# Two-layer directional conv scan: group-norm statistics moved to ScalarE, with the drain, hand-over, first load and final residual rescheduled

A Trainium2 kernel in Tile, reviewed for correctness before it was run.

## The reference

~~~python
import numpy as np
import jax
import jax.numpy as jnp
def _softmax(x, axis=-1):
    return jax.nn.softmax(x, axis=axis)
def _gelu(x):
    return jax.nn.gelu(x, approximate=True)
def _silu(x):
    return jax.nn.silu(x)
def _sigmoid(x):
    return jax.nn.sigmoid(x)
def _layernorm(x, axis=-1, eps=1e-5):
    m = jnp.mean(x, axis=axis, keepdims=True)
    v = jnp.var(x, axis=axis, keepdims=True)
    return (x - m) / jnp.sqrt(v + eps)
def _scatter_add(tgt, idx, src, axis=0):
    return tgt.at[idx].add(src)
def _segment_sum(src, seg, n):
    return jax.ops.segment_sum(src, seg, n)
kernel_name = 'mk_conv_preact_d2_conv_nchw48_bc757a'
def setup_inputs(seed: int = 0):
    np.random.seed(seed)
    _w = jnp.asarray
    def _rec_inputs():
        import jax
        import jax.numpy as jnp
        _gk = jax.random.key(seed)
        x = -0.0004039 + 1 * jax.random.normal(jax.random.fold_in(_gk, 1), (32, 48, 64, 128), jnp.float32)
        return x
    x = _rec_inputs()
    def _L0_conv_setup():
        import jax, jax.numpy as jnp
        import numpy as np
        B, C, H, W = (32, 48, 64, 128)
        K = 5
        def _conv1d(x, w, b):
            y = jax.lax.conv_general_dilated(x, w, window_strides=(1,), padding=[(2, 2)], dimension_numbers=('NCH', 'OIH', 'NCH'))
            return y + b[None, :, None]
        key = jax.random.key(seed)
        ks = jax.random.split(key, 7)
        s = 0.02
        return {'x': jax.random.normal(ks[0], (B, C, H, W), dtype=jnp.float32), 'down_w': jax.random.normal(ks[1], (C, C, K), dtype=jnp.float32) * s, 'down_b': jax.random.normal(ks[2], (C,), dtype=jnp.float32) * s, 'right_w': jax.random.normal(ks[3], (C, C, K), dtype=jnp.float32) * s, 'right_b': jax.random.normal(ks[4], (C,), dtype=jnp.float32) * s, 'left_w': jax.random.normal(ks[5], (C, C, K), dtype=jnp.float32) * s, 'left_b': jax.random.normal(ks[6], (C,), dtype=jnp.float32) * s}
    _L0_conv_all = _L0_conv_setup()
    _L0_conv_in = {k: v for k, v in _L0_conv_all.items() if k in ('down_w', 'down_b', 'right_w', 'right_b', 'left_w', 'left_b', )}
    del _L0_conv_all
    def _L1_conv_setup():
        import jax, jax.numpy as jnp
        import numpy as np
        B, C, H, W = (32, 48, 64, 128)
        K = 5
        def _conv1d(x, w, b):
            y = jax.lax.conv_general_dilated(x, w, window_strides=(1,), padding=[(2, 2)], dimension_numbers=('NCH', 'OIH', 'NCH'))
            return y + b[None, :, None]
        key = jax.random.key(seed)
        ks = jax.random.split(key, 7)
        s = 0.02
        return {'x': jax.random.normal(ks[0], (B, C, H, W), dtype=jnp.float32), 'down_w': jax.random.normal(ks[1], (C, C, K), dtype=jnp.float32) * s, 'down_b': jax.random.normal(ks[2], (C,), dtype=jnp.float32) * s, 'right_w': jax.random.normal(ks[3], (C, C, K), dtype=jnp.float32) * s, 'right_b': jax.random.normal(ks[4], (C,), dtype=jnp.float32) * s, 'left_w': jax.random.normal(ks[5], (C, C, K), dtype=jnp.float32) * s, 'left_b': jax.random.normal(ks[6], (C,), dtype=jnp.float32) * s}
    _L1_conv_all = _L1_conv_setup()
    _L1_conv_in = {k: v for k, v in _L1_conv_all.items() if k in ('down_w', 'down_b', 'right_w', 'right_b', 'left_w', 'left_b', )}
    del _L1_conv_all
    return {
        "x": x,
        "L0_conv_down_w": _L0_conv_in["down_w"],
        "L0_conv_down_b": _L0_conv_in["down_b"],
        "L0_conv_right_w": _L0_conv_in["right_w"],
        "L0_conv_right_b": _L0_conv_in["right_b"],
        "L0_conv_left_w": _L0_conv_in["left_w"],
        "L0_conv_left_b": _L0_conv_in["left_b"],
        "L1_conv_down_w": _L1_conv_in["down_w"],
        "L1_conv_down_b": _L1_conv_in["down_b"],
        "L1_conv_right_w": _L1_conv_in["right_w"],
        "L1_conv_right_b": _L1_conv_in["right_b"],
        "L1_conv_left_w": _L1_conv_in["left_w"],
        "L1_conv_left_b": _L1_conv_in["left_b"],
    }
def reference(x, L0_conv_down_w, L0_conv_down_b, L0_conv_right_w, L0_conv_right_b, L0_conv_left_w, L0_conv_left_b, L1_conv_down_w, L1_conv_down_b, L1_conv_right_w, L1_conv_right_b, L1_conv_left_w, L1_conv_left_b):
    import jax
    import jax.numpy as jnp
    def _L0_conv_ref(x, down_w, down_b, right_w, right_b, left_w, left_b):
        import jax, jax.numpy as jnp
        import numpy as np
        B, C, H, W = (32, 48, 64, 128)
        K = 5
        def _conv1d(x, w, b):
            y = jax.lax.conv_general_dilated(x, w, window_strides=(1,), padding=[(2, 2)], dimension_numbers=('NCH', 'OIH', 'NCH'))
            return y + b[None, :, None]
        Bb, Cc, Hh, Ww = x.shape
        def step(w, b):
            def f(carry, inp):
                nxt = inp + _conv1d(carry, w, b)
                return (nxt, nxt)
            return f
        xs = jnp.moveaxis(x, 2, 0)
        d0 = xs[0]
        _, d_rest = jax.lax.scan(step(down_w, down_b), d0, xs[1:])
        D = jnp.concatenate([d0[None], d_rest], 0)
        seq = jnp.concatenate([D[Hh - 3::-1], D[Hh - 1:Hh]], 0)
        u0 = D[Hh - 1]
        _, u_rest = jax.lax.scan(step(down_w, down_b), u0, seq)
        U = jnp.concatenate([u0[None], u_rest], 0)[::-1]
        ws = jnp.moveaxis(jnp.moveaxis(U, 0, 2), 3, 0)
        r0 = ws[0]
        _, r_rest = jax.lax.scan(step(right_w, right_b), r0, ws[1:])
        R = jnp.concatenate([r0[None], r_rest], 0)
        l0 = R[Ww - 1]
        _, l_rest = jax.lax.scan(step(left_w, left_b), l0, R[Ww - 2::-1])
        L = jnp.concatenate([l0[None], l_rest], 0)[::-1]
        return jnp.moveaxis(L, 0, 3)
    def _L1_conv_ref(x, down_w, down_b, right_w, right_b, left_w, left_b):
        import jax, jax.numpy as jnp
        import numpy as np
        B, C, H, W = (32, 48, 64, 128)
        K = 5
        def _conv1d(x, w, b):
            y = jax.lax.conv_general_dilated(x, w, window_strides=(1,), padding=[(2, 2)], dimension_numbers=('NCH', 'OIH', 'NCH'))
            return y + b[None, :, None]
        Bb, Cc, Hh, Ww = x.shape
        def step(w, b):
            def f(carry, inp):
                nxt = inp + _conv1d(carry, w, b)
                return (nxt, nxt)
            return f
        xs = jnp.moveaxis(x, 2, 0)
        d0 = xs[0]
        _, d_rest = jax.lax.scan(step(down_w, down_b), d0, xs[1:])
        D = jnp.concatenate([d0[None], d_rest], 0)
        seq = jnp.concatenate([D[Hh - 3::-1], D[Hh - 1:Hh]], 0)
        u0 = D[Hh - 1]
        _, u_rest = jax.lax.scan(step(down_w, down_b), u0, seq)
        U = jnp.concatenate([u0[None], u_rest], 0)[::-1]
        ws = jnp.moveaxis(jnp.moveaxis(U, 0, 2), 3, 0)
        r0 = ws[0]
        _, r_rest = jax.lax.scan(step(right_w, right_b), r0, ws[1:])
        R = jnp.concatenate([r0[None], r_rest], 0)
        l0 = R[Ww - 1]
        _, l_rest = jax.lax.scan(step(left_w, left_b), l0, R[Ww - 2::-1])
        L = jnp.concatenate([l0[None], l_rest], 0)[::-1]
        return jnp.moveaxis(L, 0, 3)
    def _gn(v, G=16, eps=1e-5):
        B_, C_, H_, W_ = v.shape
        g = v.reshape(B_, G, C_ // G, H_, W_)
        m = jnp.mean(g, axis=(2, 3, 4), keepdims=True)
        s = jnp.var(g, axis=(2, 3, 4), keepdims=True)
        return ((g - m) / jnp.sqrt(s + eps)).reshape(v.shape)
    def _ln_c(v, eps=1e-6):
        m = jnp.mean(v, axis=1, keepdims=True)
        s = jnp.var(v, axis=1, keepdims=True)
        return (v - m) / jnp.sqrt(s + eps)
    def _ln_t(v, eps=1e-5):
        m = jnp.mean(v, axis=-1, keepdims=True)
        s = jnp.var(v, axis=-1, keepdims=True)
        return (v - m) / jnp.sqrt(s + eps)
    def _to_tokens(v):
        B_, C_, H_, W_ = v.shape
        return v.reshape(B_, C_, H_ * W_).transpose(0, 2, 1)
    def _from_tokens(t, like):
        B_, C_, H_, W_ = like.shape
        return t.transpose(0, 2, 1).reshape(B_, C_, H_, W_)
    x = x + _L0_conv_ref(_gn(x), L0_conv_down_w, L0_conv_down_b, L0_conv_right_w, L0_conv_right_b, L0_conv_left_w, L0_conv_left_b)
    x = x + _L1_conv_ref(_gn(x), L1_conv_down_w, L1_conv_down_b, L1_conv_right_w, L1_conv_right_b, L1_conv_left_w, L1_conv_left_b)
    return x
~~~

## The kernel before

This version passed the check below.

~~~python
from contextlib import ExitStack
import concourse.bass as bass
import concourse.tile as tile
from concourse import mybir
from concourse._compat import with_exitstack
F32 = mybir.dt.float32
AF = mybir.ActivationFunctionType
ALU = mybir.AluOpType
C = 48
ODD = 64
P = ODD + C
TAPS = 5
GROUPS = 16
GN_EPS = 1e-5
SIDES = (slice(0, C), slice(ODD, ODD + C))
GB = 8
HB = GB // 2
E8 = 8
FULL = 128
NG = E8 * C // FULL
SHIFT = 20
CH = 2
RB = 8
DOWN, RIGHT, LEFT = range(3)
LOADS = tuple(slice(a, b) for a, b in ((0, 4), (4, 12), (12, 20))) + tuple(
    slice(a, min(a + 8, 64)) for a in range(20, 64, 8)
)
EARLY = 3
PRODUCTS = (
    (0, 0, 0),
    (0, 1, 0),
    (1, 0, 0),
    (1, 1, 0),
    (2, 0, -1),
    (2, 1, 0),
    (1, 2, 0),
    (0, 2, 1),
    (2, 2, 0),
)
def pieces():
    for e in range(E8):
        lo = C * e
        while lo < C * (e + 1):
            hi = min(C * (e + 1), (lo // FULL + 1) * FULL)
            yield e, lo - C * e, hi - C * e, lo // FULL, lo % FULL
            lo = hi
PIECES = tuple(pieces())
@with_exitstack
def kernel_body(
    ctx: ExitStack,
    tc: tile.TileContext,
    x: bass.AP,
    w: bass.AP,
    bias: bass.AP,
    mask: bass.AP,
    out: bass.AP,
):
    nc = tc.nc
    B, _, H, W = x.shape
    HP = H // 2
    NK = W // E8
    N = NK * GB
    ROW = NG * N
    PAIR = W * GB
    NGRP = B // GB
    NCH = HP // CH
    cpool = ctx.enter_context(tc.tile_pool(name="cpool", bufs=1))
    stat_pool = ctx.enter_context(tc.tile_pool(name="stat", bufs=2))
    dram = ctx.enter_context(tc.tile_pool(name="dram", bufs=1, space=bass.MemoryType.DRAM))
    ps_row = ctx.enter_context(
        tc.tile_pool(name="ps_row", bufs=1, space=bass.MemoryType.PSUM)
    )
    ps_col = ctx.enter_context(
        tc.tile_pool(name="ps_col", bufs=2, space=bass.MemoryType.PSUM)
    )
    ps_stat = ctx.enter_context(
        tc.tile_pool(name="ps_stat", bufs=1, space=bass.MemoryType.PSUM)
    )
    def const(shape, name):
        return cpool.tile(shape, F32, tag=name, name=name)
    arena = const([FULL, SHIFT * ROW + HP * PAIR], "arena")
    wd = const([FULL, len(PRODUCTS), FULL], "wd")
    wc = const([P, 2, 3, P], "wc")
    bd = const([FULL, 2, NG], "bd")
    bc = const([P, 2, 3], "bc")
    mask_sb = const([P, P], "mask_sb")
    maskp = const([P, NG, FULL], "maskp")
    last = const([FULL, ROW], "last")
    nats = [const([P, CH, PAIR], f"nat{i}") for i in range(2)]
    perms = [const([P, CH, PAIR], f"perm{i}") for i in range(2)]
    stages = [
        [dram.tile([H, C, PAIR], F32, tag=f"{k}{g}", name=f"{k}{g}") for g in range(NGRP)]
        for k in ("xin", "mid")
    ]
    rows = arena[:, 0 : H * ROW].rearrange("p (h o n) -> p h o n", h=H, o=NG)
    cols = arena[0:P, SHIFT * ROW :].rearrange(
        "p (q e k b) -> p q e k b", q=HP, e=E8, k=NK
    )
    nc.gpsimd.memset(arena[32:64], 0.0)
    for t in nats + perms:
        nc.vector.memset(t[32:64], 0.0)
    nc.vector.memset(wd, 0.0)
    nc.scalar.dma_start(mask_sb, mask)
    nc.scalar.dma_start(bc, bias)
    for e, c0, c1, o, p0 in PIECES:
        nc.scalar.dma_start(bd[p0 : p0 + c1 - c0, :, o], bias[c0:c1, :, DOWN])
        nc.scalar.dma_start(maskp[:, o, p0 : p0 + c1 - c0], mask[:, c0:c1])
    def load_row_weights(layer: int, eng):
        for eo, a0, a1, o, m0 in PIECES:
            for k in range(TAPS):
                shift, ei = divmod(eo + k - TAPS // 2, E8)
                d, si = divmod(k, 2)
                for e, c0, c1, i, p0 in PIECES:
                    if e == ei:
                        eng.dma_start(
                            wd[
                                p0 : p0 + c1 - c0,
                                PRODUCTS.index((i, o, shift)),
                                m0 : m0 + a1 - a0,
                            ],
                            w[SIDES[si], layer, DOWN, d, SIDES[0]][c0:c1, a0:a1],
                        )
    def load_col_weights(layer: int, eng):
        eng.dma_start(wc, w[:, layer, RIGHT : LEFT + 1])
    def stat_tile(n, name, key):
        return stat_pool.tile([P, n], F32, tag=name, name=f"{name}_{key}")
    def collect(st, j: int, t, key: str):
        for b in range(GB):
            nc.vector.bn_stats(st[:, b, j, :], t[:, b])
    def scaling(st, key: str):
        mv = stat_tile(2 * GB, "mv", key).rearrange("p (b k) -> p b k", k=2)
        for b in range(GB):
            nc.vector.bn_aggr(mv[:, b], st[:, b].rearrange("p j k -> p (j k)"))
        ps = ps_stat.tile([FULL, NG + 1, 2 * GB], F32, tag="ps_stat", name=f"ps_{key}")
        nc.tensor.matmul(ps[0:P, NG, 0:GB], mask_sb, mv[:, :, 0], start=True, stop=True)
        pair = stat_tile(2 * GB, "pair", key)
        nc.vector.tensor_copy(pair[:, 0:GB], mv[:, :, 0])
        dev = stat_tile(GB, "dev", key)
        nc.vector.tensor_tensor(dev, mv[:, :, 0], ps[0:P, NG, 0:GB], ALU.subtract)
        sq = stat_tile(GB, "sq", key)
        nc.vector.tensor_tensor(sq, dev, dev, ALU.mult)
        nc.vector.tensor_tensor(pair[:, GB:], sq, mv[:, :, 1], ALU.add)
        for o in range(NG):
            nc.tensor.matmul(ps[:, o], maskp[:, o], pair, start=True, stop=True)
        def small(name, bufs=None):
            t = stat_pool.tile(
                [FULL, NG * GB], F32, tag=name, name=f"{name}_{key}", bufs=bufs
            )
            return t.rearrange("p (o b) -> p o b", o=NG)
        var = small("var")
        nc.vector.tensor_scalar(var, ps[:, 0:NG, GB:], GN_EPS, None, ALU.add)
        mean = small("mean")
        nc.vector.tensor_copy(mean, ps[:, 0:NG, 0:GB])
        std = small("std")
        nc.scalar.activation(std, var, AF.Sqrt)
        r0 = small("r0")
        nc.vector.reciprocal(r0, std)
        t0 = small("t0")
        nc.vector.tensor_tensor(t0, var, r0, ALU.mult)
        t1 = small("t1")
        nc.vector.tensor_tensor(t1, t0, r0, ALU.mult)
        t2 = small("t2")
        nc.vector.tensor_scalar(t2, t1, -0.5, 1.5, ALU.mult, ALU.add)
        scale = small("scale", 2 * NGRP)
        nc.vector.tensor_tensor(scale, r0, t2, ALU.mult)
        offset = small("offset", 2 * NGRP)
        nc.vector.scalar_tensor_tensor(offset, mean, -1.0, scale, ALU.mult, ALU.mult)
        return scale, offset
    def prepare(g: int):
        st = stat_pool.tile([P, GB, NCH, 6], F32, tag="st", name=f"st_x{g}", bufs=1)
        for j in range(NCH):
            nat, perm = nats[j % 2], perms[j % 2]
            h0 = 2 * CH * j
            nat = nat.rearrange("p r n -> p (r n)").rearrange("p (b n) -> p b n", b=GB)
            for s in range(2):
                h = h0 + s * CH
                nc.sync.dma_start(
                    nat[SIDES[s]],
                    x[g * GB : (g + 1) * GB, :, h : h + CH].rearrange(
                        "b c h w -> c b (h w)"
                    ),
                )
            collect(st, j, nat, f"x{g}_{j}")
            nat = nat.rearrange("p b (r k e) -> p r e k b", r=CH, e=E8)
            perm5 = perm.rearrange("p r (e k b) -> p r e k b", e=E8, k=NK)
            for r in range(CH):
                nc.gpsimd.tensor_copy(perm5[:, r], nat[:, r])
            for s in range(2):
                h = h0 + s * CH
                nc.sync.dma_start(
                    stages[0][g][h : h + CH].rearrange("h c n -> c h n"), perm[SIDES[s]]
                )
            yield
        return scaling(st, f"x{g}")
    def fetch(layer: int, g: int, j: int, scale, offset):
        hs = LOADS[j]
        src = stages[layer][g][hs].rearrange("h c (e n) -> e c h n", e=E8)
        for e, c0, c1, o, p0 in PIECES:
            nc.sync.dma_start(rows[p0 : p0 + c1 - c0, hs, o], src[e][c0:c1])
        view = rows[:, hs].rearrange("p h o (k b) -> p o b h k", b=GB)
        for o in range(NG):
            for b in range(GB):
                nc.scalar.activation(
                    view[:, o, b],
                    view[:, o, b],
                    AF.Identity,
                    bias=offset[:, o, b : b + 1],
                    scale=scale[:, o, b : b + 1],
                )
    def hand_over(j: int):
        qs = slice(RB // 2 * j, RB // 2 * (j + 1))
        for r in range(2):
            src = rows[:, RB * j : RB * (j + 1)].rearrange("p (q r) o n -> r o p q n", r=2)
            dst = cols[SIDES[r], qs].rearrange("p q e k b -> e p q (k b)")
            for e, c0, c1, o, p0 in PIECES:
                nc.sync.dma_start(dst[e][c0:c1], src[r, o][p0 : p0 + c1 - c0])
    def residual(layer: int, g: int, q: int, i: int, st):
        nat, perm = nats[i % 2], perms[i % 2]
        src = stages[layer][g].rearrange("(q r) c n -> r c q n", r=2)
        for r in range(2):
            nc.sync.dma_start(nat[SIDES[r]], src[r, :, q : q + CH])
        res = cols[:, q : q + CH].rearrange("p q e k b -> p q (e k b)")
        if layer == 0:
            nc.gpsimd.tensor_tensor(res, res, nat, ALU.add)
            dst = stages[1][g].rearrange("(q r) c n -> r c q n", r=2)
            for r in range(2):
                nc.sync.dma_start(dst[r, :, q : q + CH], res[SIDES[r]])
            collect(
                st,
                i,
                cols[:, q : q + CH].rearrange("p q e k b -> p b (q e k)"),
                f"m{g}_{i}",
            )
        else:
            for t in range(CH):
                nc.gpsimd.tensor_tensor(
                    perm[:, t].rearrange("p (b k e) -> p b k e", b=GB, k=NK),
                    cols[:, q + t].rearrange("p e k b -> p b k e"),
                    nat[:, t].rearrange("p (e k b) -> p b k e", e=E8, k=NK),
                    ALU.add,
                )
                for r in range(2):
                    nc.sync.dma_start(
                        out[g * GB : (g + 1) * GB, :, 2 * (q + t) + r].rearrange(
                            "b c w -> c b w"
                        ),
                        perm[SIDES[r], t].rearrange("p (b w) -> p b w", b=GB),
                    )
    def row_step(layer: int, key: str, prev, inp, dst):
        ps = [
            ps_row.tile([FULL, N], F32, tag=f"row{o}", name=f"row{o}_{key}")
            for o in range(NG)
        ]
        left = [sum(1 for p in PRODUCTS if p[1] == o) for o in range(NG)]
        seen = [0] * NG
        for n, (i, o, s) in enumerate(PRODUCTS):
            seen[o] += 1
            a, b = max(0, -s) * GB, N - max(0, s) * GB
            nc.tensor.matmul(
                ps[o][:, a:b],
                wd[:, n],
                prev[:, i, a + s * GB : b + s * GB],
                start=seen[o] == 1,
                stop=seen[o] == left[o],
            )
            if seen[o] == left[o]:
                nc.vector.scalar_tensor_tensor(
                    dst[:, o], ps[o], bd[:, layer, o : o + 1], inp[:, o], ALU.add, ALU.add
                )
    def col_step(layer: int, way: int, half: int, key: str, v0: int, v1: int):
        def col(v):
            k, e = divmod(v, E8)
            return cols[:, :, e, k, half * HB : (half + 1) * HB]
        prev, dst = col(v0), col(v1)
        ps = ps_col.tile([P, HP, HB], F32, tag=f"col{half}", name=f"col_{key}")
        wt = wc[:, way - RIGHT]
        nc.tensor.matmul(ps, wt[:, 1], prev, start=True, stop=False)
        nc.tensor.matmul(
            ps[:, 1:HP], wt[:, 0], prev[:, 0 : HP - 1], start=False, stop=False
        )
        nc.tensor.matmul(
            ps[:, 0 : HP - 1], wt[:, 2], prev[:, 1:HP], start=False, stop=True
        )
        nc.vector.scalar_tensor_tensor(
            dst, ps, bc[:, layer, way : way + 1], dst, ALU.add, ALU.add
        )
    passes = [(layer, g) for layer in range(2) for g in range(NGRP)]
    coeffs = {}
    mid_stats = {}
    def drive(gen, key):
        coeffs[key] = yield from gen
    def drain(n: int):
        layer, g = passes[n]
        st = None
        if layer == 0:
            st = stat_pool.tile([P, GB, NCH, 6], F32, tag="st", name=f"st_m{g}", bufs=1)
        first = (H - SHIFT) * ROW // (CH * PAIR) + 1
        order = list(range(first)) + list(range(NCH - 1, first - 1, -1))
        loads = list(range(EARLY, len(LOADS))) if n + 1 < len(passes) else []
        for i, j in enumerate(order):
            residual(layer, g, CH * j, i, st)
            free = SHIFT + (i + 1) * CH * PAIR // ROW
            while loads and (i >= first or LOADS[loads[0]].stop <= free):
                fetch(*passes[n + 1], loads.pop(0), *coeffs[passes[n + 1]])
            yield
        if layer == 0:
            coeffs[1, g] = scaling(st, f"m{g}")
    def scans(n: int):
        layer, g = passes[n]
        key = f"{layer}{g}"
        for h in range(1, H):
            row_step(layer, f"{key}d{h}", rows[:, h - 1], rows[:, h], rows[:, h])
            yield "down", h
        nc.gpsimd.tensor_copy(last, rows[:, H - 1].rearrange("p o n -> p (o n)"))
        end = last.rearrange("p (o n) -> p o n", o=NG)
        for h in range(H - 2, -1, -1):
            row_step(
                layer, f"{key}u{h}", rows[:, h + 1], rows[:, h - 1] if h else end, rows[:, h]
            )
            if h % RB == 0:
                hand_over(h // RB)
            yield "up", h
        for v in range(1, W):
            for half in range(2):
                col_step(layer, RIGHT, half, f"{key}r{v}{half}", v - 1, v)
            yield "right", v
        for v in range(W - 2, -1, -1):
            for half in range(2):
                col_step(layer, LEFT, half, f"{key}l{v}{half}", v + 1, v)
            yield "left", v
    load_row_weights(0, nc.scalar)
    load_col_weights(0, nc.scalar)
    for _ in drive(prepare(0), (0, 0)):
        pass
    for j in range(len(LOADS)):
        fetch(0, 0, j, *coeffs[0, 0])
    for n, (layer, g) in enumerate(passes):
        nxt = passes[n + 1] if n + 1 < len(passes) else None
        left_over = drain(n - 1) if n else None
        ahead = None
        if nxt and nxt[0] == 0:
            ahead = drive(prepare(nxt[1]), nxt)
        for stage, i in scans(n):
            if stage in ("down", "up") and left_over:
                t = i if stage == "down" else 2 * H - 2 - i
                due = t % 2 == 0 if t <= 18 else t % 6 == 0
                if due and next(left_over, "end") == "end":
                    left_over = None
            if stage == "right":
                if ahead and i % 7 == 0 and next(ahead, "end") == "end":
                    ahead = None
                if i == 1 and nxt and nxt[0] != layer:
                    load_row_weights(nxt[0], nc.sync)
            if stage == "left" and nxt and i % 32 == 31 and i < 96:
                fetch(*nxt, 2 - i // 32, *coeffs[nxt])
        if nxt and nxt[0] != layer:
            load_col_weights(nxt[0], nc.sync)
    for _ in drain(len(passes) - 1):
        pass
_WAYS = ("down", "right", "left")
def _weights(np, inputs):
    w = np.zeros((P, 2, 3, 3, P), np.float32)
    b = np.zeros((P, 2, 3), np.float32)
    for layer in range(2):
        for way, name in enumerate(_WAYS):
            taps = np.asarray(inputs[f"L{layer}_conv_{name}_w"]).transpose(2, 1, 0)
            bias = np.asarray(inputs[f"L{layer}_conv_{name}_b"])
            for so in range(2):
                b[SIDES[so], layer, way] = bias
                for si in range(2):
                    for d in range(3):
                        k = 2 * (d - 1) + si - so + TAPS // 2
                        if 0 <= k < TAPS:
                            w[SIDES[si], layer, way, d, SIDES[so]] = taps[k]
    return w, b
def _group_mask(np):
    group = np.full(P, -1)
    for s in SIDES:
        group[s] = np.arange(C) // (C // GROUPS)
    same = (group[:, None] == group[None, :]) & (group[:, None] >= 0)
    return np.where(same, np.float32(GROUPS / (2 * C)), np.float32(0))
def kernel(**inputs):
    import numpy as np
    import concourse.bacc as bacc
    from concourse.bass_utils import run_bass_kernel_spmd
    x = np.ascontiguousarray(inputs["x"])
    w, b = _weights(np, inputs)
    arrays = {"in_x": x, "in_w": w, "in_b": b, "in_mask": _group_mask(np)}
    nc = bacc.Bacc("TRN2", target_bir_lowering=False, num_devices=1)
    args = [
        nc.dram_tensor(name, a.shape, mybir.dt.from_np(a.dtype), kind="ExternalInput").ap()
        for name, a in arrays.items()
    ]
    args.append(nc.dram_tensor("out_0", x.shape, F32, kind="ExternalOutput").ap())
    with tile.TileContext(nc) as tc:
        kernel_body(tc, *args)
    r = run_bass_kernel_spmd(nc, [arrays], core_ids=[0])
    return r.results[0]["out_0"]
~~~

## The change

The change takes the group-norm statistics off VectorE, which the row and column scans need. ScalarE computes sums and squared deviations with `accum_out`, in `input_moments` for every batch group but the first and in `result_moments` for every group, and `scaling` combines the parts. The first `prepare` uses free parts of the arena as extra load buffers, and the last row hand-overs are split smaller. The final pass emits its residual in four column quarters, three of them while the left scan is still running, and row loads move to the scalar DMA queue.

~~~diff
--- before.py
+++ after.py
@@ -25,8 +25,9 @@
 LOADS = tuple(slice(a, b) for a, b in ((0, 4), (4, 12), (12, 20))) + tuple(
     slice(a, min(a + 8, 64)) for a in range(20, 64, 8)
 )
 EARLY = 3
+SPLITS = {4: 8, 2: 4, 0: 2}
 PRODUCTS = (
     (0, 0, 0),
     (0, 1, 0),
     (1, 0, 0),
@@ -95,9 +96,9 @@
     rows = arena[:, 0 : H * ROW].rearrange("p (h o n) -> p h o n", h=H, o=NG)
     cols = arena[0:P, SHIFT * ROW :].rearrange(
         "p (q e k b) -> p q e k b", q=HP, e=E8, k=NK
     )
-    nc.gpsimd.memset(arena[32:64], 0.0)
+    nc.gpsimd.memset(arena[32:64, H * ROW + 7 * CH * PAIR :], 0.0)
     for t in nats + perms:
         nc.vector.memset(t[32:64], 0.0)
     nc.vector.memset(wd, 0.0)
     nc.scalar.dma_start(mask_sb, mask)
@@ -123,24 +124,61 @@
     def load_col_weights(layer: int, eng):
         eng.dma_start(wc, w[:, layer, RIGHT : LEFT + 1])
     def stat_tile(n, name, key):
         return stat_pool.tile([P, n], F32, tag=name, name=f"{name}_{key}")
-    def collect(st, j: int, t, key: str):
-        for b in range(GB):
-            nc.vector.bn_stats(st[:, b, j, :], t[:, b])
-    def scaling(st, key: str):
-        mv = stat_tile(2 * GB, "mv", key).rearrange("p (b k) -> p b k", k=2)
-        for b in range(GB):
-            nc.vector.bn_aggr(mv[:, b], st[:, b].rearrange("p j k -> p (j k)"))
+    class Moments:
+        def __init__(self, parts: int, n: int, key: str):
+            self.T, self.n, self.key = parts, n, key
+            mean = stat_tile(GB * parts, f"mean{parts}", key)
+            dev2 = stat_tile(GB * parts, f"dev2{parts}", key)
+            self.mean = mean.rearrange("p (b t) -> p b t", t=parts)
+            self.dev2 = dev2.rearrange("p (b t) -> p b t", t=parts)
+    def collect(mo, t: int, views, key: str):
+        bs = slice(min(views), max(views) + 1)
+        for b, view in views.items():
+            nc.scalar.activation(
+                view, view, AF.Identity, accum_out=mo.mean[:, b, t : t + 1]
+            )
+        neg = stat_tile(GB, "neg", key)
+        nc.gpsimd.tensor_scalar(neg[:, bs], mo.mean[:, bs, t], -1.0 / mo.n, None, ALU.mult)
+        nc.gpsimd.tensor_scalar(
+            mo.mean[:, bs, t], mo.mean[:, bs, t], 1.0 / mo.n, None, ALU.mult
+        )
+        for b, view in views.items():
+            nc.scalar.activation(
+                view,
+                view,
+                AF.Square,
+                bias=neg[:, b : b + 1],
+                accum_out=mo.dev2[:, b, t : t + 1],
+            )
+    def scaling(mo):
+        key, T = mo.key, mo.T
         ps = ps_stat.tile([FULL, NG + 1, 2 * GB], F32, tag="ps_stat", name=f"ps_{key}")
-        nc.tensor.matmul(ps[0:P, NG, 0:GB], mask_sb, mv[:, :, 0], start=True, stop=True)
         pair = stat_tile(2 * GB, "pair", key)
-        nc.vector.tensor_copy(pair[:, 0:GB], mv[:, :, 0])
-        dev = stat_tile(GB, "dev", key)
-        nc.vector.tensor_tensor(dev, mv[:, :, 0], ps[0:P, NG, 0:GB], ALU.subtract)
-        sq = stat_tile(GB, "sq", key)
+        if T > 1:
+            total = stat_tile(GB, "total", key)
+            nc.vector.tensor_reduce(total, mo.mean, mybir.AxisListType.X, ALU.add)
+            nc.vector.tensor_scalar(pair[:, 0:GB], total, 1.0 / T, None, ALU.mult)
+        else:
+            nc.vector.tensor_copy(pair[:, 0:GB], mo.mean[:, :, 0])
+        nc.tensor.matmul(ps[0:P, NG, 0:GB], mask_sb, pair[:, 0:GB], start=True, stop=True)
+        mean_p = stat_tile(GB, "mean_p", key)
+        nc.vector.tensor_copy(mean_p, ps[0:P, NG, 0:GB])
+        dev = stat_tile(GB * T, f"dev{T}", key).rearrange("p (b t) -> p b t", t=T)
+        nc.vector.tensor_tensor(
+            dev, mo.mean, mean_p.unsqueeze(2).to_broadcast([P, GB, T]), ALU.subtract
+        )
+        sq = stat_tile(GB * T, f"sq{T}", key).rearrange("p (b t) -> p b t", t=T)
         nc.vector.tensor_tensor(sq, dev, dev, ALU.mult)
-        nc.vector.tensor_tensor(pair[:, GB:], sq, mv[:, :, 1], ALU.add)
+        all_sq = stat_tile(GB * T, f"all{T}", key).rearrange("p (b t) -> p b t", t=T)
+        nc.vector.scalar_tensor_tensor(all_sq, mo.dev2, 1.0 / mo.n, sq, ALU.mult, ALU.add)
+        if T > 1:
+            total2 = stat_tile(GB, "total2", key)
+            nc.vector.tensor_reduce(total2, all_sq, mybir.AxisListType.X, ALU.add)
+            nc.vector.tensor_scalar(pair[:, GB:], total2, 1.0 / T, None, ALU.mult)
+        else:
+            nc.vector.tensor_copy(pair[:, GB:], all_sq[:, :, 0])
         for o in range(NG):
             nc.tensor.matmul(ps[:, o], maskp[:, o], pair, start=True, stop=True)
         def small(name, bufs=None):
             t = stat_pool.tile(
@@ -165,12 +203,43 @@
         nc.vector.tensor_tensor(scale, r0, t2, ALU.mult)
         offset = small("offset", 2 * NGRP)
         nc.vector.scalar_tensor_tensor(offset, mean, -1.0, scale, ALU.mult, ALU.mult)
         return scale, offset
+    def input_moments(g: int):
+        parts, n = 2, H * W // 4
+        mo = Moments(parts, n, f"x{g}")
+        coeffs[0, g] = mo
+        for b in range(GB):
+            for t in range(parts):
+                tile_ = perms[t].rearrange("p r n -> p (r n)")
+                flat = x[g * GB + b].rearrange("c (s t h) w -> s t c (h w)", s=2, t=parts)
+                for s in range(2):
+                    nc.sync.dma_start(tile_[SIDES[s]], flat[s, t])
+                collect(mo, t, {b: tile_}, f"x{g}_{b}{t}")
+                yield
+        coeffs[0, g] = scaling(mo)
+    def result_moments(g: int):
+        mo = Moments(NCH, W * CH, f"m{g}")
+        src = stages[1][g].rearrange("(q r) c n -> r c q n", r=2)
+        for j in range(NCH):
+            t = perms[j % 2]
+            for r in range(2):
+                nc.sync.dma_start(t[SIDES[r]], src[r, :, CH * j : CH * (j + 1)])
+            view = t.rearrange("p q (n b) -> p b (q n)", b=GB)
+            collect(mo, j, {b: view[:, b] for b in range(GB)}, f"m{g}_{j}")
+            yield
+        coeffs[1, g] = scaling(mo)
     def prepare(g: int):
-        st = stat_pool.tile([P, GB, NCH, 6], F32, tag="st", name=f"st_x{g}", bufs=1)
+        first = g == 0
+        if first:
+            st = cpool.tile([P, GB, NCH, 6], F32, tag="st", name="st")
         for j in range(NCH):
             nat, perm = nats[j % 2], perms[j % 2]
+            if first and j >= 2:
+                at = H * ROW + CH * PAIR * (j - 2 if j < 9 else j - 16)
+                nat = arena[0:P, at : at + CH * PAIR].rearrange("p (r n) -> p r n", r=CH)
+                eng = nc.vector if j % 2 else nc.gpsimd
+                eng.memset(nat[32:64], 0.0)
             h0 = 2 * CH * j
             nat = nat.rearrange("p r n -> p (r n)").rearrange("p (b n) -> p b n", b=GB)
             for s in range(2):
                 h = h0 + s * CH
@@ -179,9 +248,11 @@
                     x[g * GB : (g + 1) * GB, :, h : h + CH].rearrange(
                         "b c h w -> c b (h w)"
                     ),
                 )
-            collect(st, j, nat, f"x{g}_{j}")
+            if first:
+                for b in range(GB):
+                    nc.vector.bn_stats(st[:, b, j, :], nat[:, b])
             nat = nat.rearrange("p b (r k e) -> p r e k b", r=CH, e=E8)
             perm5 = perm.rearrange("p r (e k b) -> p r e k b", e=E8, k=NK)
             for r in range(CH):
                 nc.gpsimd.tensor_copy(perm5[:, r], nat[:, r])
@@ -190,14 +261,21 @@
                 nc.sync.dma_start(
                     stages[0][g][h : h + CH].rearrange("h c n -> c h n"), perm[SIDES[s]]
                 )
             yield
-        return scaling(st, f"x{g}")
+        if first:
+            mo = Moments(1, 1, "x0")
+            mv = stat_tile(2 * GB, "mv", "x0").rearrange("p (b k) -> p b k", k=2)
+            for b in range(GB):
+                nc.vector.bn_aggr(mv[:, b], st[:, b].rearrange("p j k -> p (j k)"))
+            nc.vector.tensor_copy(mo.mean[:, :, 0], mv[:, :, 0])
+            nc.vector.tensor_copy(mo.dev2[:, :, 0], mv[:, :, 1])
+            coeffs[0, 0] = scaling(mo)
     def fetch(layer: int, g: int, j: int, scale, offset):
         hs = LOADS[j]
         src = stages[layer][g][hs].rearrange("h c (e n) -> e c h n", e=E8)
         for e, c0, c1, o, p0 in PIECES:
-            nc.sync.dma_start(rows[p0 : p0 + c1 - c0, hs, o], src[e][c0:c1])
+            nc.scalar.dma_start(rows[p0 : p0 + c1 - c0, hs, o], src[e][c0:c1])
         view = rows[:, hs].rearrange("p h o (k b) -> p o b h k", b=GB)
         for o in range(NG):
             for b in range(GB):
                 nc.scalar.activation(
@@ -206,32 +284,27 @@
                     AF.Identity,
                     bias=offset[:, o, b : b + 1],
                     scale=scale[:, o, b : b + 1],
                 )
-    def hand_over(j: int):
-        qs = slice(RB // 2 * j, RB // 2 * (j + 1))
+    def hand_over(h0: int, h1: int):
+        qs = slice(h0 // 2, h1 // 2)
         for r in range(2):
-            src = rows[:, RB * j : RB * (j + 1)].rearrange("p (q r) o n -> r o p q n", r=2)
+            eng = nc.scalar if r and h1 <= RB else nc.sync
+            src = rows[:, h0:h1].rearrange("p (q r) o n -> r o p q n", r=2)
             dst = cols[SIDES[r], qs].rearrange("p q e k b -> e p q (k b)")
             for e, c0, c1, o, p0 in PIECES:
-                nc.sync.dma_start(dst[e][c0:c1], src[r, o][p0 : p0 + c1 - c0])
-    def residual(layer: int, g: int, q: int, i: int, st):
+                eng.dma_start(dst[e][c0:c1], src[r, o][p0 : p0 + c1 - c0])
+    def residual(layer: int, g: int, q: int, i: int):
         nat, perm = nats[i % 2], perms[i % 2]
         src = stages[layer][g].rearrange("(q r) c n -> r c q n", r=2)
         for r in range(2):
             nc.sync.dma_start(nat[SIDES[r]], src[r, :, q : q + CH])
-        res = cols[:, q : q + CH].rearrange("p q e k b -> p q (e k b)")
         if layer == 0:
-            nc.gpsimd.tensor_tensor(res, res, nat, ALU.add)
+            res = cols[:, q : q + CH].rearrange("p q e k b -> p q (e k b)")
+            nc.gpsimd.tensor_tensor(nat, res, nat, ALU.add)
             dst = stages[1][g].rearrange("(q r) c n -> r c q n", r=2)
             for r in range(2):
-                nc.sync.dma_start(dst[r, :, q : q + CH], res[SIDES[r]])
-            collect(
-                st,
-                i,
-                cols[:, q : q + CH].rearrange("p q e k b -> p b (q e k)"),
-                f"m{g}_{i}",
-            )
+                nc.sync.dma_start(dst[r, :, q : q + CH], nat[SIDES[r]])
         else:
             for t in range(CH):
                 nc.gpsimd.tensor_tensor(
                     perm[:, t].rearrange("p (b k e) -> p b k e", b=GB, k=NK),
@@ -245,8 +318,46 @@
                             "b c w -> c b w"
                         ),
                         perm[SIDES[r], t].rearrange("p (b w) -> p b w", b=GB),
                     )
+    def last_residual(g: int, part: int):
+        kn = NK // 4
+        ks = slice(part * kn, (part + 1) * kn)
+        nq = 4 * CH
+        for i, q in enumerate(range(0, HP, nq)):
+            nat, perm = nats[i % 2], perms[i % 2]
+            nat = nat.rearrange("p r n -> p (r n)").rearrange(
+                "p (q e n) -> p q e n", q=nq, e=E8
+            )
+            perm = perm.rearrange("p r n -> p (r n)").rearrange("p (q n) -> p q n", q=nq)
+            for t in range(nq):
+                for r in range(2):
+                    nc.sync.dma_start(
+                        nat[SIDES[r], t],
+                        stages[1][g][2 * (q + t) + r].rearrange(
+                            "c (e k b) -> c e k b", e=E8, k=NK
+                        )[:, :, ks],
+                    )
+            for t in range(nq):
+                eng = nc.vector if part == 0 and t % 3 else nc.gpsimd
+                eng.tensor_tensor(
+                    perm[:, t].rearrange("p (b k e) -> p b k e", b=GB, k=kn),
+                    cols[:, q + t, :, ks].rearrange("p e k b -> p b k e"),
+                    nat[:, t].rearrange("p e (k b) -> p b k e", k=kn),
+                    ALU.add,
+                )
+                for r in range(2):
+                    dma = nc.scalar if part == 0 and r else nc.sync
+                    dma.dma_start(
+                        out[
+                            g * GB : (g + 1) * GB,
+                            :,
+                            2 * (q + t) + r,
+                            part * kn * E8 : (part + 1) * kn * E8,
+                        ].rearrange("b c w -> c b w"),
+                        perm[SIDES[r], t].rearrange("p (b w) -> p b w", b=GB),
+                    )
+            yield
     def row_step(layer: int, key: str, prev, inp, dst):
         ps = [
             ps_row.tile([FULL, N], F32, tag=f"row{o}", name=f"row{o}_{key}")
             for o in range(NG)
@@ -285,27 +396,20 @@
             dst, ps, bc[:, layer, way : way + 1], dst, ALU.add, ALU.add
         )
     passes = [(layer, g) for layer in range(2) for g in range(NGRP)]
     coeffs = {}
-    mid_stats = {}
-    def drive(gen, key):
-        coeffs[key] = yield from gen
     def drain(n: int):
         layer, g = passes[n]
-        st = None
-        if layer == 0:
-            st = stat_pool.tile([P, GB, NCH, 6], F32, tag="st", name=f"st_m{g}", bufs=1)
+        nxt = passes[n + 1]
         first = (H - SHIFT) * ROW // (CH * PAIR) + 1
         order = list(range(first)) + list(range(NCH - 1, first - 1, -1))
-        loads = list(range(EARLY, len(LOADS))) if n + 1 < len(passes) else []
+        loads = list(range(EARLY, len(LOADS)))
         for i, j in enumerate(order):
-            residual(layer, g, CH * j, i, st)
+            residual(layer, g, CH * j, i)
             free = SHIFT + (i + 1) * CH * PAIR // ROW
             while loads and (i >= first or LOADS[loads[0]].stop <= free):
-                fetch(*passes[n + 1], loads.pop(0), *coeffs[passes[n + 1]])
+                fetch(*nxt, loads.pop(0), *coeffs[nxt])
             yield
-        if layer == 0:
-            coeffs[1, g] = scaling(st, f"m{g}")
     def scans(n: int):
         layer, g = passes[n]
         key = f"{layer}{g}"
         for h in range(1, H):
@@ -316,10 +420,12 @@
         for h in range(H - 2, -1, -1):
             row_step(
                 layer, f"{key}u{h}", rows[:, h + 1], rows[:, h - 1] if h else end, rows[:, h]
             )
-            if h % RB == 0:
-                hand_over(h // RB)
+            if h % RB == 0 and h:
+                hand_over(h, h + RB)
+            elif h in SPLITS:
+                hand_over(h, SPLITS[h])
             yield "up", h
         for v in range(1, W):
             for half in range(2):
                 col_step(layer, RIGHT, half, f"{key}r{v}{half}", v - 1, v)
@@ -329,35 +435,65 @@
                 col_step(layer, LEFT, half, f"{key}l{v}{half}", v + 1, v)
             yield "left", v
     load_row_weights(0, nc.scalar)
     load_col_weights(0, nc.scalar)
-    for _ in drive(prepare(0), (0, 0)):
+    for _ in prepare(0):
         pass
     for j in range(len(LOADS)):
         fetch(0, 0, j, *coeffs[0, 0])
+    def advance(gens, name):
+        if name in gens and next(gens[name], "end") == "end":
+            del gens[name]
+    side = {}
     for n, (layer, g) in enumerate(passes):
         nxt = passes[n + 1] if n + 1 < len(passes) else None
-        left_over = drain(n - 1) if n else None
-        ahead = None
+        if n:
+            side["drain"] = drain(n - 1)
         if nxt and nxt[0] == 0:
-            ahead = drive(prepare(nxt[1]), nxt)
+            side["moments"] = input_moments(nxt[1])
+        elif n == NGRP - 1:
+            side["moments"] = result_moments(0)
         for stage, i in scans(n):
-            if stage in ("down", "up") and left_over:
+            if stage in ("down", "up"):
                 t = i if stage == "down" else 2 * H - 2 - i
-                due = t % 2 == 0 if t <= 18 else t % 6 == 0
-                if due and next(left_over, "end") == "end":
-                    left_over = None
+                if (t % 3 == 0) if t <= 27 else t % 6 == 0:
+                    advance(side, "drain")
+                if t % 7 == 1:
+                    advance(side, "moments")
             if stage == "right":
-                if ahead and i % 7 == 0 and next(ahead, "end") == "end":
-                    ahead = None
-                if i == 1 and nxt and nxt[0] != layer:
-                    load_row_weights(nxt[0], nc.sync)
-            if stage == "left" and nxt and i % 32 == 31 and i < 96:
-                fetch(*nxt, 2 - i // 32, *coeffs[nxt])
+                if i == 1:
+                    while "drain" in side:
+                        advance(side, "drain")
+                    while "moments" in side:
+                        advance(side, "moments")
+                    if nxt and nxt[0] == 0:
+                        side["prepare"] = prepare(nxt[1])
+                    if NGRP - 1 <= n < 2 * NGRP - 2:
+                        side["moments"] = result_moments(n + 2 - NGRP)
+                    if nxt and nxt[0] != layer:
+                        load_row_weights(nxt[0], nc.sync)
+                if i % 7 == 0:
+                    advance(side, "prepare")
+                if i % 15 == 0:
+                    advance(side, "moments")
+            if stage == "left":
+                if i == W - 2:
+                    while "prepare" in side:
+                        advance(side, "prepare")
+                if nxt and i % 32 == 31 and i < 96:
+                    fetch(*nxt, 2 - i // 32, *coeffs[nxt])
+                if i % 15 == 0:
+                    advance(side, "moments")
+                if not nxt and i % 32 == 0:
+                    side["last"] = last_residual(g, i // 32)
+                if not nxt and i % 8 == 0:
+                    advance(side, "last")
+        while "moments" in side:
+            advance(side, "moments")
+        while "last" in side:
+            advance(side, "last")
         if nxt and nxt[0] != layer:
             load_col_weights(nxt[0], nc.sync)
-    for _ in drain(len(passes) - 1):
-        pass
 _WAYS = ("down", "right", "left")
 def _weights(np, inputs):
     w = np.zeros((P, 2, 3, 3, P), np.float32)
     b = np.zeros((P, 2, 3), np.float32)
~~~

## The check

The check is the build for the chip, then a run in the instruction-level simulator with its race detector on. The run must end, and the outputs must be finite and agree with the reference within bounds. The ways it can end:

A. it passes
B. a data race: two accesses to the same memory (SBUF, PSUM or DRAM) that nothing orders, a PSUM bank conflict among them
C. a semaphore race: a wait that different increments can meet, or an increment or clear that is not ordered with a wait and can change what the wait sees
D. deadlock or hang: instructions wait on each other for ever, whether the build finds the cycle, the simulator stops, or the run times out
E. NaN or inf turns up in an output or on the way
F. wrong values: finite, but they differ from the reference by more than the check allows
G. a read of memory that was never written or still holds another tile's data, or an access out of bounds
H. the build refuses the kernel: no space, an operand or instruction that the hardware rules do not allow, or a check of the builder such as low-precision accumulation
I. the chip stops the program with an error

## The review, before the run

**SBUF space (least trusted).** Bytes per partition, with one region per tag and `bufs` slots in each:
- `arena` has 7680 + 32768 = 40448 floats, or 161792 B. `nats` and `perms` take 32768 B.
- `wd` takes 4608, `wc` 2688, `bd` and `bc` 64, `mask_sb` 448, `maskp` 1536, `last` 1536 and `st` 3072. The `cpool` total is 208512 B.
- Before the change, the stat tags other than `st` took 3264 B: `mv` 128, `pair` 128, `dev` and `sq` 128, seven `small` tags 1344, `scale` and `offset` 1536. The kernel came to 211776 B.
- Now `stat_tile(GB * parts, ...)` with `parts` = NCH = 16 gives 512 B tiles, in two slots each, for `mean16`, `dev216`, `dev16`, `sq16` and `all16`. That alone is 5120 B. The 2-part and 1-part tags add 960 B. The others (`neg`, `pair`, `total`, `mean_p`, `total2`, `mv`) take 512 B, and the small tags 2880 B. The stat pool is about 9472 B.
- The total is about 217984 B. The Trainium skill's "SBUF — State Buffer" page gives about 208 KiB usable, or 212992 B. The old kernel fitted with 1216 B to spare; the new one is about 4990 B over. All pools stay open together in one `ExitStack`, so nothing is given back.

**DMA shapes.** In `last_residual`, `nat[SIDES[r], t]` is [48, 8, 32], while the source `[:, :, ks]` is [48, 8, 4, 8]. The element counts agree and k, b merge, but the other compute-data DMAs here match shapes exactly. A strict builder would refuse this one too.

**Gap partitions 48..63, if it builds.** `nc.gpsimd.tensor_tensor(nat, res, nat, ALU.add)` now writes all 112 partitions of `nat`; the old code wrote `res`.
- The gap of `cols` over arena columns 7680..24576 holds row data, because rows use all 128 partitions and `hand_over` writes only `SIDES`.
- So `drain(0)` in pass 1 leaves nonzero sums in the `nats` gap.
- `prepare(2)` copies them into `perms` with a 112-partition `tensor_copy`.
- In pass 2, `input_moments(3)` squares each `perms` tile in place eight times. The DMAs refresh only `SIDES`. Gap values of spread about 2 pass the fp32 limit around the sixth squaring, then give inf − inf.
- The `mask_sb` matmul multiplies that by zero weights, and 0 × NaN spreads to every partition. This would be a sure NaN if the build gets through.

**Checked and found safe.**
- Arena gap initialisation: `prepare(0)` clears 10240..38912 for j = 2..15, the first memset covers 38912..40448, and row fetches cover 7680..24576. Nothing is left unwritten.
- Drain pacing: residuals at t = 3, 6, …, 27 issue the row loads at t = 6, 9, 15, 18, 24 and 27, ahead of rows 20, 28, 36, 44, 52 and 60. The last residual is at t = 66, before the first `hand_over` at t = 70.
- `SPLITS`: h = 4, 2, 0 hand over rows 4..8, 2..4 and 0..2, with no row missed.
- Coefficients: `input_moments` and `result_moments(0)` are drained at right i = 1. Later `result_moments` are drained at the end of the pass, before their fetches.
- `result_moments(3)` starts in pass 5, after `drain(3)` wrote `stages[1][3]` in pass 4.
- `last_residual`: four chunks per quarter, at i = 96, 88, 80, 72 and so on. A generator is replaced only after its work is emitted.
- PSUM: 3 + 4 + 1 = 8 banks, as before. `ps_stat` groups are closed one after another.
- Variance: within-part plus between-part deviations with mask 1/6 is correct.
- Ordering: buffer reuse and DRAM stages go through Tile's tracking; there are no manual semaphores.

Chances: A 3%, B 1%, C 1%, D 2%, E 24%, F 2%, G 2%, H 64%, I 1%.

Forecast: H

## The result

The version was refused by the build.

~~~text
ValueError: Not enough space for pool "stat" with 9.25 kb per partition, max_allocated=0 in MemoryType.SB. There was 4.21875 kb per partition left
  Pool allocated at kernel.py:69
  line 532, in kernel: kernel_body(tc, *args)
~~~

## The repair

A later version passed the same check. Against the failing version:

~~~diff
--- before.py
+++ after.py
@@ -86,6 +86,7 @@
     bc = const([P, 2, 3], "bc")
     mask_sb = const([P, P], "mask_sb")
     maskp = const([P, NG, FULL], "maskp")
+    sides = const([P, 1], "sides")
     last = const([FULL, ROW], "last")
     nats = [const([P, CH, PAIR], f"nat{i}") for i in range(2)]
     perms = [const([P, CH, PAIR], f"perm{i}") for i in range(2)]
@@ -101,6 +102,9 @@
     for t in nats + perms:
         nc.vector.memset(t[32:64], 0.0)
     nc.vector.memset(wd, 0.0)
+    nc.vector.memset(sides, 1.0)
+    nc.vector.memset(sides[32:64], 0.0)
+    nc.vector.memset(sides[32:48], 1.0)
     nc.scalar.dma_start(mask_sb, mask)
     nc.scalar.dma_start(bc, bias)
     for e, c0, c1, o, p0 in PIECES:
@@ -124,7 +128,8 @@
     def load_col_weights(layer: int, eng):
         eng.dma_start(wc, w[:, layer, RIGHT : LEFT + 1])
     def stat_tile(n, name, key):
-        return stat_pool.tile([P, n], F32, tag=name, name=f"{name}_{key}")
+        bufs = 1 if n > 2 * GB else None
+        return stat_pool.tile([P, n], F32, tag=name, name=f"{name}_{key}", bufs=bufs)
     class Moments:
         def __init__(self, parts: int, n: int, key: str):
             self.T, self.n, self.key = parts, n, key
@@ -136,7 +141,7 @@
         bs = slice(min(views), max(views) + 1)
         for b, view in views.items():
             nc.scalar.activation(
-                view, view, AF.Identity, accum_out=mo.mean[:, b, t : t + 1]
+                view, view, AF.Identity, scale=sides, accum_out=mo.mean[:, b, t : t + 1]
             )
         neg = stat_tile(GB, "neg", key)
         nc.gpsimd.tensor_scalar(neg[:, bs], mo.mean[:, bs, t], -1.0 / mo.n, None, ALU.mult)
@@ -231,7 +236,10 @@
     def prepare(g: int):
         first = g == 0
         if first:
-            st = cpool.tile([P, GB, NCH, 6], F32, tag="st", name="st")
+            at = H * ROW + 7 * CH * PAIR
+            st = arena[0:P, at : at + GB * NCH * 6].rearrange(
+                "p (b j k) -> p b j k", b=GB, j=NCH
+            )
         for j in range(NCH):
             nat, perm = nats[j % 2], perms[j % 2]
             if first and j >= 2:
~~~

## Which parts matter

Each of these was run through the same check:

- the repair without its part at lines 104 to 104 (from `nc.scalar.dma_start(mask_sb, mask)`) of the failing version: was refused by the build ("  line 536, in kernel: with tile.TileContext(nc) as tc:")
- the repair without its part at lines 139 to 139 (from `view, view, AF.Identity, accum_out=mo.mean[:, b, t : t + 1]`) of the failing version: produced NaN or inf ("NonfiniteError: dt.float32@perm1_84_set:[[2048, 112], [1, 2048]]_acted has 32768 nonfinite elements, 14.285714285714285%")
- only the part of the repair at lines 89 to 89 (from `last = const([FULL, ROW], "last")`) of the failing version: was refused by the build, as before
- only the part of the repair at lines 127 to 127 (from `return stat_pool.tile([P, n], F32, tag=name, name=f"{name}_{key}")`) of the failing version: was refused by the build, as before
- only the part of the repair at lines 234 to 234 (from `st = cpool.tile([P, GB, NCH, 6], F32, tag="st", name="st")`) of the failing version: was refused by the build, as before
- the repair without its part at lines 127 to 127 (from `return stat_pool.tile([P, n], F32, tag=name, name=f"{name}_{key}")`) of the failing version: was refused by the build, as before

## Why

The fault is SBUF space. `Moments` and `scaling` keep one value per batch entry and part: `mean = stat_tile(GB * parts, f"mean{parts}", key)`. `result_moments` passes `NCH` = 16 parts, so each such tile holds 128 floats, or 512 B per partition. There are five such tags (`mean16`, `dev216`, `dev16`, `sq16`, `all16`). The pool has `bufs=2`, so they take 5120 B.

The other tags of the stat pool are:
- the 2-part and 1-part tags: 640 + 320 B;
- `neg`, `total`, `mean_p`, `total2`, `pair`, `mv`: 512 B;
- seven `small` tags: 1344 B;
- `scale` and `offset`, eight slots each: 1536 B.

The sum is 9472 B, exactly the message's 9.25 kb. The `cpool` tiles, with `st` now among them, come to 208512 B, and the message reports 4.21875 kb, or 4320 B, left. The pool is short by 5152 B. Moving `st` from the stat pool to `cpool` did not change the total. Without `st`, the old stat pool held 3264 B, so the new tags add 6208 B where 1056 B were spare.

Two parts of the repair remove the refusal, and both are needed:
- `bufs = 1 if n > 2 * GB else None` gives the five 512 B tags one slot each, saving 2560 B. The pool falls to 6912 B.
- `st = arena[0:P, at : at + GB * NCH * 6]` takes 3072 B out of `cpool`, leaving 7392 B, or 7360 B once `sides` has its padded 32 B.

Then 6912 B fits in 7360 B. The runs agree. The `st` part alone leaves 9472 against 7392. The `bufs` part alone leaves 6912 against 4320. The repair without the `bufs` part leaves 9472 against 7360. All three were refused as before. The whole repair without only the `st` part was not run; by the same sum it would need 6912 of 4288 B.

These parts cure the shortage. The new home of `st` starts at column 24576 + 14336 = 38912 and takes 768 columns. The first `prepare` uses columns 10240 to 38912 for its load buffers and row fetches stop at 24576, so nothing else needs that place until `hand_over`, after `st` has been aggregated.

The three `sides` parts have nothing to do with the refusal; the tile declaration alone was refused as before. They cure a second fault that the refusal hid. `nc.gpsimd.tensor_tensor(nat, res, nat, ALU.add)` writes all 112 partitions, gap 48..63 included, and the gap of `res` overlays row data wherever `res` lies below arena column 24576. A later `prepare` copies that gap into `perms`, and `collect` then squares it in place, trip after trip, while the DMAs refresh only `SIDES`. With `scale=sides` the gap is multiplied by zero before each squaring.

The run without that argument built and then stopped with 32768 nonfinite elements, 14.2857 % of a [112, 2048] tile. That is 16 × 2048, the size of the gap.

Not settled: where the 160 B between the builder's room (212832 B) and 208 KiB go; in which trip the overflow comes; and why the repair without the `sides` memsets is refused, since only a traceback line is printed. That `sides` then has no writer fits, but the text does not say so.

## On a chip

The build stops before any program exists, so nothing reaches a chip. The Trainium skill's SBUF page gives 224 KiB active per partition less a 16 KiB descriptor scratch; the 217984 B counted here would fit the memory itself but run into that reserve. Whether an overlap there would hurt this kernel, whose DMAs come only from the sync and scalar queues, is not shown.

## The review in hindsight

The forecast was right, and the deciding step was the sum over tags and slots. "The stat pool is about 9472 B" is exactly the tool's 9.25 kb. The usable limit it took was 160 B above the builder's, so "about 4990 B over" was really 5152 B; that did not affect the verdict.

The warning about the gap partitions also held. The review said of gap partitions 48..63 that they "would be a sure NaN if the build gets through". The run of the repair without `scale=sides` ended with nonfinite elements filling 16 of 112 partitions' worth of a `perm` tile. The exact pass and squaring that the review named are not confirmed.

One claim was wrong: "A strict builder would refuse this one too", about the DMA in `last_residual` from a [48, 8, 4, 8] source into a [48, 8, 32] tile. The repair leaves those lines alone and the later version passes. The review had itself noted that the counts agree and that k and b merge.

## What to carry to other kernels

When a change adds tiles to a pool in a nearly full SBUF, sum tag size times slots over every open pool and compare it with the usable room; a tile widened by a loop count is paid once per slot. Moving a buffer from one open SBUF pool to another with the same slot count saves nothing, while laying it over a stretch of an existing buffer does; check that the stretch is idle for the whole life of the moved buffer. After a build refusal, keep looking: lanes that no DMA refreshes, updated in place on every trip, can hold a second fault that shows only once the kernel builds.
